# A change to a kernel

A Trainium2 kernel in Tile for eight cores. Each change is traced through the code before it is run; then its result is given, and at the end why.

## The inputs

From the reference program:

~~~python
kernel_name = 'mk_adj_resnorm_d2_adj_512_d5411a'
~~~

The reference program's inputs, by name, type and shape, before any split over the cores:

~~~text
x: bfloat16 [4096, 512]
adj: bfloat16 [4096, 4096]
L0_gnn_Wq: bfloat16 [512, 512]
L0_gnn_bq: bfloat16 [512]
L0_gnn_Wk: bfloat16 [512, 512]
L0_gnn_bk: bfloat16 [512]
L0_gnn_Wv: bfloat16 [512, 512]
L0_gnn_bv: bfloat16 [512]
L1_gnn_W1: bfloat16 [512, 128]
L1_gnn_b1: bfloat16 [128]
L1_gnn_W2: bfloat16 [128, 512]
L1_gnn_b2: bfloat16 [512]
~~~

## The kernel

This version passes the check below.

~~~python
from concourse import mybir
import concourse.bass as bass
from concourse.masks import make_identity
from concourse.dve_ops import TENSOR_ADD_SAT
from concourse.libnrt import PhysicalAddress, get_dma_mask_from_physical, logical_to_physical_core_id
BF = mybir.dt.bfloat16
F32 = mybir.dt.float32
I32 = mybir.dt.int32
ALU = mybir.AluOpType
AF = mybir.ActivationFunctionType
ENG = mybir.EngineType
CORES = ("core_a", "core_b", "hbm")
GROUPS = [list(range(8))]
EPS = 1e-5
HALF_SCALE = 0.5 / 512 ** 0.5
LAG = 10
NM = 32 - LAG
WARM = 6
NS = 30
CLAMP = 35.0
SUM_LO, SUM_HI = 1e-20, 1e30
PARTIES = [(0, (1, 2)), (0, (4, 5, 6)), (0, (3, 7)),
           (1, (0, 1, 2)), (1, (4, 5, 6)), (1, (3, 7)),
           (2, (0, 1, 2, 3, 4, 5, 6)), (2, (7,)),
           (3, (0, 1, 2, 3, 4, 5, 6)), (3, (7,))]
def party(v, rank):
    return [u == v and rank in ranks for u, ranks in PARTIES].index(True)
def input_shard_spec():
    return {"adj": (CORES, None), "L0_gnn_Wk": (None, CORES)}
def kernel(tc, ins, outs):
    nc = tc.nc
    x, adj = ins["x"], ins["adj"]
    out = outs[0]
    with tc.sbuf_pool(name="keep", bufs=1) as keep, tc.psum_pool(name="ps", bufs=8) as ps:
        def bank(shape, dt, name):
            return ps.tile(shape, dt, name=name, tag="bank")
        stage_cm = tc.sbuf_pool(name="stage", bufs=1)
        stage = stage_cm.__enter__()
        wq = keep.tile([128, 4, 512], BF, name="wq", tag="a")
        wk = stage.tile([128, 4, 64], BF, name="wk")
        xo = stage.tile([128, 4, 512], BF, name="xo")
        xs = stage.tile([128, 512], BF, name="xs")
        xq = stage.tile([128, 3, 4, 128], BF, name="xq")
        bq = stage.tile([128, 4], BF, name="bq")
        nc.scalar.dma_start(out=bq[:], in_=ins["L0_gnn_bq"][:].rearrange("(p k) -> p k", k=4))
        pid = nc.scalar.partition_id()
        def x_tiles(p):
            half = nc.s_assert_within(p >> 2, 0, 1)
            quarter = nc.s_assert_within(p & 3, 0, 3)
            v = x[:, :].rearrange("(s q p u) d -> q u p s d", s=4, q=2, u=4)
            return v[bass.ds(half, 1), bass.ds(quarter, 1)].rearrange("q u p s d -> p (q u s) d")
        nc.scalar.dma_start(out=xs[:], in_=x_tiles(pid)[:, 0, :])
        nc.scalar.dma_start(out=xo[:], in_=x[bass.ds(pid * 512, 512), :].rearrange("(p v) d -> p v d", v=4))
        eps = keep.tile([128, 1], F32, name="eps")
        nc.vector.memset(eps[:], EPS)
        e0 = stage.tile([128, 1], F32, name="e0")
        nc.scalar.activation(e0[:], eps[:], AF.Exp)
        nc.sync.dma_start(out=wk[:], in_=ins["L0_gnn_Wk"][:, :].rearrange("(p k) d -> p k d", k=4))
        for k in (0, 2):
            nc.sync.dma_start(out=wq[:, k:k + 2, :], in_=ins["L0_gnn_Wq"][:, :].rearrange("(p k) d -> p k d", k=4)[:, k:k + 2, :])
        ident = keep.tile([128, 128], BF, name="ident")
        make_identity(nc, ident[:])
        ones = keep.tile([128, 128], BF, name="ones")
        nc.vector.memset(ones[:], 1.0)
        warm = stage.tile([128, 512], BF, name="warm", tag="bv_r")
        nc.vector.memset(warm[:], 0.0)
        warm_ps = bank([128, 512], F32, "warm_ps")
        for _ in range(WARM):
            nc.tensor.matmul(warm_ps[:], lhsT=warm[:, 0:128], rhs=warm[:], start=True, stop=True)
        XT = keep.tile([128, 32, 512], BF, name="XT", tag="xt")
        xn = keep.tile([128, 32, 512], BF, name="xn")
        adjT = keep.tile([128, 32, 512], BF, name="adjT")
        PT = keep.tile([128, 32, 512], BF, name="PT")
        acc = keep.tile([128, 2, 512], F32, name="acc")
        nc.gpsimd.memset(acc[:], 0.0)
        qT = keep.tile([128, 4, 512], BF, name="qT")
        xoT = stage.tile([128, 4, 512], BF, name="xoT", tag="c")
        wvt = keep.tile([128, 4, 512], BF, name="wvt")
        w1 = keep.tile([128, 4, 128], BF, name="w1")
        w2 = keep.tile([128, 512], BF, name="w2")
        b1b = keep.tile([128, 128], BF, name="b1b")
        b2b = keep.tile([128, 512], BF, name="b2b")
        xb = keep.tile([128, 4, 512], F32, name="xb")
        sums = keep.tile([128, 4], F32, name="sums")
        rcp = keep.tile([128, 4], F32, name="rcp")
        ob = [keep.tile([128, 4, 128], BF, name=f"ob{v}") for v in range(4)]
        def load_quads(name, src, c0, as_=None):
            if as_ is None:
                as_ = stage.tile([128, 16, 128], BF, name=name, tag="as", bufs=3)
            for a in range(4):
                c1 = c0 + 128 * a
                nc.sync.dma_start(out=as_[32 * a:32 * a + 32],
                                  in_=src[:, c1:c1 + 128].rearrange("(b c) f -> c b f", c=32))
            return as_
        def load_adj(r, as_=None):
            return load_quads(f"as{r}", adj, 512 * r, as_)
        def xcols(t, d):
            return xn[:, t, :].rearrange("p (q u) -> p u q", u=4)[:, d, :]
        def load_xn(r, lo=0, hi=4):
            nc.sync.dma_start(out=xn[:, 4 * r + lo:4 * r + hi, :],
                              in_=x[512 * r:512 * r + 512, :].rearrange("(p v) d -> p v d", v=4)[:, lo:hi, :])
        def spread(dst, u, as_):
            nc.vector.transpose(out=dst.rearrange("p (b c) -> p b c", c=32),
                                in_=as_[:].rearrange("p b (q u) -> p b u q", u=4)[:, :, u, :])
        sends = {}
        def transpose_tile(s, tp=None):
            xm = stage.tile([128, 512], BF, name=f"xm{s}", tag="xm", bufs=2)
            if s == 0:
                for m in range(4):
                    nc.tensor.transpose(tp[:, m, :], xs[:].rearrange("p (q m) -> p m q", m=4)[:, m, :], ident[:])
                nc.scalar.copy(xm[:], tp[:].rearrange("p m q -> p (m q)"))
            else:
                nc.vector.transpose(out=xm[:].rearrange("p (u b c) -> p u b c", u=4, c=32),
                                    in_=xq[:, s - 1].rearrange("p b (q u) -> p u b q", u=4))
            sends[s] = xm
        def send_tile(cc, s):
            inc = cc.remote_dma_broadcast_einops(XT[:, 8 * s:8 * s + 8, :], sends[s][:], remote_sem=cc.sems[s],
                                                 repeat="R p f -> S p R f")
            cc.wait_inc(cc.sems[s], inc, acquire=[XT[:, 8 * s:8 * s + 8, :]])
        def scores(t, name, sp=None, ms=range(4)):
            if sp is None:
                sp = bank([128, 512], F32, name)
            for m in ms:
                nc.tensor.matmul(sp[:], lhsT=XT[:, t, 128 * m:128 * m + 128], rhs=qT[:, m, :], start=(m == 0), stop=(m == 3))
            return sp
        def row_sums(tag):
            sm = bank([128, 4], F32, f"sum_ps{tag}")
            srcs = [acb[:, h, :] for h in range(2)] + [PT[:, t, :] for t in range(NS, 32)]
            for v in range(4):
                for k, a in enumerate(srcs):
                    nc.tensor.matmul(sm[:, v:v + 1], lhsT=a.rearrange("p (q v) -> p v q", v=4)[:, v, :], rhs=ones[:, 0:1],
                                     start=(k == 0), stop=(k == len(srcs) - 1))
            return sm
        ORDER = {ENG.PE, ENG.DVE, ENG.Activation, ENG.SP}
        ms = stage.tile([128, 8, 256], BF, name="ms", tag="b")
        mu = stage.tile([64, 8, 16], BF, name="mu")
        with tc.collective(replica_groups=GROUPS, sems=6, shared_outs=[XT[:], ms[:], mu[:]]) as cc, tc.manual_schedule(engines=ORDER):
            pid_sp = nc.sync.partition_id()
            table = stage.tile([64, 16], BF, name="table")
            nc.vector.reduce_max(table[:], ident[0:64, 0:64].rearrange("p (j u) -> p j u", u=4), axis=mybir.AxisListType.X)
            pick = stage.tile([64, 4], BF, name="pick")
            nc.vector.reduce_max(pick[:], ident[0:64, 0:64].rearrange("p (j u) -> p u j", u=4), axis=mybir.AxisListType.X)
            mine = stage.tile([128, 64, 4], BF, name="mine")
            mine_u = stage.tile([64, 16], BF, name="mine_u")
            mp = [bank([128, 64], F32, f"mp{d}") for d in range(4)]
            for k in range(4):
                for d in range(4):
                    nc.tensor.matmul(mp[d][:], lhsT=wq[:, k, 128 * d:128 * d + 128], rhs=wk[:, k, :],
                                     start=(k == 0), stop=(k == 3))
            up = bank([64, 1], F32, "up")
            for k in range(4):
                nc.tensor.matmul(up[:], lhsT=wk[:, k, :], rhs=bq[:, k:k + 1], start=(k == 0), stop=(k == 3))
            def evac(on_act, dst, src):
                if on_act:
                    nc.scalar.copy(dst, src)
                else:
                    nc.vector.tensor_copy(dst, src)
            for d in range(4):
                evac(d % 2, mine[:, :, d], mp[d][:])
            uc = stage.tile([64, 1], F32, name="uc")
            nc.vector.tensor_copy(uc[:], up[:])
            nc.vector.tensor_scalar(out=mine_u[:], in0=table[:], scalar1=uc[:], scalar2=0.0, op0=ALU.mult, op1=ALU.add)
            inc = cc.remote_dma_broadcast_einops(ms[:], mine[:].rearrange("p i d -> p (i d)"), remote_sem=cc.sems[4], repeat="R p f -> S p R f")
            cc.wait_inc(cc.sems[4], inc, acquire=[ms[:]])
            inc = cc.remote_dma_broadcast_einops(mu[:], mine_u[:], remote_sem=cc.sems[5], repeat="R p f -> S p R f")
            cc.wait_inc(cc.sems[5], inc, acquire=[mu[:]])
            transpose_tile(0, bank([128, 4, 128], BF, "xt_ps0"))
            send_tile(cc, 0)
            as0 = stage.tile([128, 16, 128], BF, name="as0", tag="as", bufs=3)
            nc.gpsimd.tensor_copy(as0[:, 0, 0:1], sends[0][:, 0:1])
            staged = {0: load_adj(0, as0)}
            xt = x_tiles(pid_sp)
            def load_xq(s):
                for a in range(4):
                    nc.sync.dma_start(out=xq[32 * a:32 * a + 32, s - 1],
                                      in_=xt[:, s, 128 * a:128 * a + 128].rearrange("(b c) f -> c b f", c=32))
            load_xq(1)
            load_xn(0, 0, 2)
            staged[1] = load_adj(1)
            load_xn(0, 2, 4)
            u_sb = keep.tile([128, 4], F32, name="u_sb")
            nc.tensor.matmul(warm_ps[:], lhsT=warm[:, 0:128], rhs=warm[:], start=True, stop=True)
            for d in range(4):
                tp = bank([128, 4, 128], BF, f"xot_ps{d}")
                for v in range(4):
                    nc.tensor.transpose(tp[:, v, :], xo[:, v, 128 * d:128 * d + 128], ident[:])
                evac(d % 2 == 0, xoT[:, d, :].rearrange("p (q v) -> p v q", v=4), tp[:])
            qps = [bank([128, 512], F32, f"qp{m}") for m in range(4)]
            def qmm(m, d):
                nc.tensor.matmul(qps[m][:], lhsT=ms[:].rearrange("p r (j m d) -> p m d (r j)", m=4, d=4)[:, m, d], rhs=xoT[:, d, :],
                                 start=(d == 0), stop=(d == 3))
            for d in range(2):
                for m in range(4):
                    qmm(m, d)
            u_ps = bank([128, 4], F32, "u_ps")
            nc.tensor.matmul(u_ps[:], lhsT=mu[:].rearrange("p r j -> p (r j)"), rhs=pick[:], start=True, stop=True)
            nc.vector.tensor_scalar(out=u_sb[:], in0=u_ps[:], scalar1=HALF_SCALE, scalar2=0.0, op0=ALU.mult, op1=ALU.add)
            for m in range(4):
                qmm(m, 2)
                qmm(m, 3)
                if m % 2:
                    nc.scalar.activation(qT[:, m, :], qps[m][:], AF.Identity, bias=u_sb[:, m:m + 1], scale=HALF_SCALE)
                else:
                    nc.vector.tensor_scalar(out=qT[:, m, :], in0=qps[m][:], scalar1=HALF_SCALE, scalar2=u_sb[:, m:m + 1],
                                            op0=ALU.mult, op1=ALU.add)
            OT = None
            done = 0
            for t in range(32):
                r, u = divmod(t, 4)
                if t == 0:
                    spread(adjT[:, 0, :], 0, staged[0])
                    spread(adjT[:, 1, :], 1, staged[0])
                    bvb = stage.tile([128, 512], BF, name="bvb", tag="bv_r")
                if u == 0:
                    if r:
                        load_xn(r)
                    if r in (1, 3):
                        load_xq(2 + r // 2)
                    if r + 2 < 8:
                        staged[r + 2] = load_adj(r + 2)
                    if r == 3:
                        nc.sync.dma_start(out=bvb[:], in_=ins["L0_gnn_bv"][:].partition_broadcast(128))
                        nc.sync.dma_start(out=b2b[:], in_=ins["L1_gnn_b2"][:].partition_broadcast(128))
                        nc.sync.dma_start(out=b1b[:], in_=ins["L1_gnn_b1"][:].partition_broadcast(128))
                    if r == 6:
                        wv = load_quads("wv", ins["L0_gnn_Wv"], 0)
                    if r == 4:
                        nc.sync.dma_start(out=w1[:], in_=ins["L1_gnn_W1"][:, :].rearrange("(k p) d -> p k d", p=128))
                        nc.sync.dma_start(out=w2[:], in_=ins["L1_gnn_W2"][:, :])
                if t == 0:
                    first = [scores(e, f"s{e}", None, range(3)) for e in range(2)]
                    for e in range(2):
                        scores(e, None, first[e], (3,))
                sp = first[t] if t < 2 else scores(t, f"s{t}")
                if u % 2 == 0:
                    T = stage.tile([128, 2, 512], F32, name=f"T{t}", tag="T", bufs=2)
                nc.vector.custom_op(TENSOR_ADD_SAT, out=T[:, u % 2, :], in0=sp[:], in1=adjT[:, t, :], s0=CLAMP, s1=-3e38)
                if t in (1, 9, 17):
                    transpose_tile(1 + t // 8)
                    send_tile(cc, 1 + t // 8)
                for t2 in () if t == 0 else (2, 3) if t == 1 else (t + 2,) if t < 30 else ():
                    spread(adjT[:, t2, :], t2 % 4, staged[t2 // 4])
                if t in (27, 28, 30, 31):
                    u2 = (27, 28, 30, 31).index(t)
                    spread(wvt[:, u2, :], u2, wv)
                if t >= 30:
                    nc.scalar.activation(PT[:, t, :], T[:, u % 2, :], AF.Exp, scale=2.0)
                elif u % 2:
                    nc.scalar.activation(PT[:, t - 1:t + 1, :], T[:], AF.Exp, scale=2.0)
                    if t == NS - 1:
                        acb = stage.tile([128, 2, 512], BF, name="acb", tag="b")
                    if t < NS:
                        nc.gpsimd.tensor_tensor(out=acb[:] if t == NS - 1 else acc[:], in0=acc[:],
                                                in1=PT[:, t - 1:t + 1, :], op=ALU.add)
                if t == 18:
                    for v in range(4):
                        nc.gpsimd.tensor_tensor(out=xb[:, v, :], in0=xo[:, v, :], in1=bvb[:], op=ALU.add)
                if OT is None and t >= 5:
                    OT = [bank([128, 512], F32, f"OT{d}") for d in range(4)]
                if t >= 5:
                    target = min(NM, (2, 2, 4)[t - 5] if t < 8 else 4 + (t - 7) * (NM - 4) // 22)
                    while done < target:
                        for d in range(4):
                            nc.tensor.matmul(OT[d][:], lhsT=xcols(done, d), rhs=PT[:, done, :],
                                             start=(done == 0), stop=(done == NM - 1))
                        done += 1
                if done == NM and t == 29:
                    ots = keep.tile([128, 4, 512], F32, name="ots", tag="a")
                    for d in range(4):
                        if d % 2:
                            nc.vector.tensor_copy(ots[:, d, :], OT[d][:])
                        else:
                            nc.scalar.copy(ots[:, d, :], OT[d][:])
            assert done == NM, done
        def lag_bank(v):
            return bank([128, 4, 128], F32, f"lag{v}")
        def late_av(lp, v, d_range=range(4), t_range=range(NM, 32)):
            for d in d_range:
                for t in t_range:
                    nc.tensor.matmul(lp[:, d, :], lhsT=xcols(t, d),
                                     rhs=PT[:, t, :].rearrange("p (q v) -> p v q", v=4)[:, v, :],
                                     start=(t == NM), stop=(t == 31))
        def join(v, lp):
            nc.vector.tensor_tensor(out=ob[v][:], in0=lp[:], in1=ots[:].rearrange("p d (q v) -> p d v q", v=4)[:, :, v, :],
                                    op=ALU.add)
        with tc.manual_schedule(engines={ENG.PE}):
            lps = [lag_bank(v) for v in range(4)]
            for ts in (range(NM, 30), range(30, 32)):
                for v in range(4):
                    late_av(lps[v], v, (0,), ts)
            sm = row_sums("a")
            nc.vector.tensor_copy(sums[:], sm[:])
            ok = keep.tile([128, 4], BF, name="ok")
            ok2 = keep.tile([128, 4], BF, name="ok2")
            nc.vector.tensor_scalar(out=ok[:], in0=sums[:], scalar1=SUM_LO, scalar2=1.0, op0=ALU.is_ge, op1=ALU.mult)
            nc.vector.scalar_tensor_tensor(out=ok2[:], in0=sums[:], scalar=SUM_HI, in1=ok[:], op0=ALU.is_le, op1=ALU.mult)
            late_av(lps[0], 0, (1, 2, 3))
            join(0, lps[0])
            okp = bank([1, 1], F32, "ok_ps")
            for v in range(4):
                nc.tensor.matmul(okp[:], lhsT=ok2[:, v:v + 1], rhs=ones[:, 0:1], start=(v == 0), stop=(v == 3))
            flag = keep.tile([1, 1], I32, name="flag")
            nc.vector.tensor_scalar(out=flag[:], in0=okp[:], scalar1=511.5, scalar2=1.0, op0=ALU.is_lt, op1=ALU.mult)
            late_av(lps[1], 1, (1, 2, 3))
        bad = nc.values_load(flag[0:1, 0:1], engines=[ENG.PE, ENG.DVE, ENG.Activation, ENG.Pool, ENG.SP], min_val=0, max_val=1)
        with tc.If(bad > 0):
            rm = stage.tile([128, 2, 512], F32, name="rm", tag="T", bufs=2)
            R, mB = rm[:, 0, :], rm[:, 1, :]
            tmp2 = stage.tile([128, 2, 512], F32, name="tmp", tag="T", bufs=2)
            tmp, identf, mk = tmp2[:, 0, :], tmp2[:, 1, 0:128], tmp2[:, 1, 128:129]
            dg = stage.tile([128, 128], BF, name="dg", tag="bv_r")
            def at(tile, t):
                return tile[:, bass.ds(t, 1), :].rearrange("p o q -> p (o q)")
            def shifted(t, name):
                sp = bank([128, 512], F32, name)
                for m in range(4):
                    nc.tensor.matmul(sp[:], lhsT=at(XT, t)[:, 128 * m:128 * m + 128], rhs=qT[:, m, :],
                                     start=(m == 0), stop=(m == 3))
                nc.vector.tensor_tensor(out=tmp, in0=sp[:], in1=at(adjT, t), op=ALU.add)
            nc.vector.tensor_copy(identf, ident[:])
            nc.vector.memset(R, -3e38)
            with tc.For_i(0, 32, 1) as t:
                shifted(t, "f")
                nc.vector.tensor_tensor(out=R, in0=R, in1=tmp, op=ALU.max)
            with tc.For_i(0, 512, 128) as k:
                rp = bank([128, 128], F32, "rp")
                nc.vector.tensor_copy(tmp[:, 0:128], R[:, bass.ds(k, 128)])
                nc.tensor.transpose(rp[:], tmp[:, 0:128], identf)
                nc.vector.reduce_max(mk, rp[:], axis=mybir.AxisListType.X)
                nc.vector.tensor_scalar(out=dg[:], in0=ident[:], scalar1=mk, scalar2=0.0, op0=ALU.mult, op1=ALU.add)
                bpk = bank([128, 128], F32, "bpk")
                nc.tensor.matmul(bpk[:], lhsT=ones[:], rhs=dg[:], start=True, stop=True)
                nc.vector.tensor_copy(mB[:, bass.ds(k, 128)], bpk[:])
            nc.gpsimd.memset(acc[:], 0.0)
            nc.vector.memset(ots[:], 0.0)
            with tc.For_i(0, 32, 1) as t:
                shifted(t, "g")
                nc.vector.tensor_tensor(out=tmp, in0=tmp, in1=mB, op=ALU.subtract)
                nc.scalar.activation(at(PT, t), tmp, AF.Exp, scale=2.0)
                nc.gpsimd.tensor_tensor(out=acc[:, 0, :], in0=acc[:, 0, :], in1=at(PT, t), op=ALU.add)
                for d in range(4):
                    fo = bank([128, 512], F32, f"fo{d}")
                    nc.tensor.matmul(fo[:], lhsT=at(xn, t).rearrange("p (q u) -> p u q", u=4)[:, d, :], rhs=at(PT, t), start=True, stop=True)
                    nc.vector.tensor_tensor(out=ots[:, d, :], in0=ots[:, d, :], in1=fo[:], op=ALU.add)
            nc.vector.tensor_copy(acb[:, 0, :], acc[:, 0, :])
            sm2 = bank([128, 4], F32, "sum_psb")
            for v in range(4):
                nc.tensor.matmul(sm2[:, v:v + 1], lhsT=acb[:, 0, :].rearrange("p (q v) -> p v q", v=4)[:, v, :],
                                 rhs=ones[:, 0:1], start=True, stop=True)
            nc.vector.tensor_copy(sums[:], sm2[:])
            nc.vector.tensor_copy(ob[0][:], ots[:].rearrange("p d (q v) -> p d v q", v=4)[:, :, 0, :])
            for v in range(1, 4):
                nc.vector.memset(lps[v][:], 0.0)
            nc.gpsimd.memset(PT[:, NM:32, :], 0.0)
        nc.vector.reciprocal(rcp[:], sums[:])
        join(1, lps[1])
        stage_cm.__exit__(None, None, None)
        with tc.sbuf_pool(name="late", bufs=1) as late:
            Y = [late.tile([128, 8, 128], BF, name=f"Y{v}") for v in range(4)]
            H = [late.tile([128, 8, 128], BF, name=f"H{v}") for v in range(4)]
            fin_all = keep.tile([128, 4, 8, 512], BF, name="fin", tag="xt")
            fin = [fin_all[:, v] for v in range(4)]
            x1b = [late.tile([128, 512], BF, name=f"x1b{v}") for v in range(4)]
            def stats(z, name, n=2):
                st = late.tile([128, 6], F32, name=f"st{name}", tag="st", bufs=2)
                mv = late.tile([128, 2], F32, name=f"mv{name}", tag=f"mv{name[0]}", bufs=n)
                rstd = late.tile([128, 1], F32, name=f"rs{name}", tag=f"rs{name[0]}", bufs=n)
                nc.vector.bn_stats(out=st[:], in_=z[:])
                nc.vector.bn_aggr(out=mv[:], in_=st[:])
                nc.scalar.activation(rstd[:], mv[:, 1:2], AF.Abs_reciprocal_sqrt, bias=eps[:])
                return mv, rstd
            def project(v):
                wp = bank([128, 512], F32, f"wp{v}")
                for d in range(4):
                    nc.tensor.matmul(wp[:], lhsT=ob[v][:, d, :], rhs=wvt[:, d, :], start=(d == 0), stop=(d == 3))
                return wp
            with tc.collective(replica_groups=GROUPS, sems=18,
                               shared_outs=[t[:] for t in Y + H] + [fin_all[:]]) as cc:
                x1 = [None] * 4
                x1T = [None] * 4
                z, mvs, rstds = [None] * 4, [None] * 4, [None] * 4
                def first_z(v, wp):
                    z[v] = late.tile([128, 512], F32, name=f"z{v}")
                    nc.vector.scalar_tensor_tensor(out=z[v][:], in0=wp[:], scalar=rcp[:, v:v + 1], in1=xb[:, v, :],
                                                   op0=ALU.mult, op1=ALU.add)
                def first_stats(v):
                    mvs[v], rstds[v] = stats(z[v], f"a{v}", 4)
                def first_norm(v):
                    x1[v] = late.tile([128, 512], BF, name=f"x1_{v}", tag="x1", bufs=2)
                    nc.vector.tensor_scalar(out=x1[v][:], in0=z[v][:], scalar1=mvs[v][:, 0:1], scalar2=rstds[v][:],
                                            op0=ALU.subtract, op1=ALU.mult)
                def add_b2(v):
                    nc.vector.tensor_scalar(out=z[v][:], in0=z[v][:], scalar1=mvs[v][:, 0:1], scalar2=rstds[v][:],
                                            op0=ALU.subtract, op1=ALU.mult)
                    nc.vector.tensor_tensor(out=x1b[v][:], in0=z[v][:], in1=b2b[:], op=ALU.add)
                def turn(v):
                    tp = bank([128, 4, 128], BF, f"x1t_ps{v}")
                    for k in range(4):
                        nc.tensor.transpose(tp[:, k, :], x1[v][:, 128 * k:128 * k + 128], ident[:])
                    x1T[v] = late.tile([128, 4, 128], BF, name=f"x1T{v}", tag="x1T", bufs=2)
                    nc.scalar.copy(x1T[v][:], tp[:])
                def send_y(v):
                    yp = bank([128, 128], F32, f"yp{v}")
                    for k in range(4):
                        nc.tensor.matmul(yp[:], lhsT=x1T[v][:, k, :], rhs=w1[:, k, :], start=(k == 0), stop=(k == 3))
                    yb = late.tile([128, 128], BF, name=f"yb{v}")
                    nc.scalar.copy(yb[:], yp[:])
                    inc = cc.remote_dma_broadcast_einops(Y[v][:], yb[:], remote_sem=cc.sems[v], repeat="R p f -> S p R f")
                    cc.wait_inc(cc.sems[v], inc, acquire=[Y[v][:]])
                order = tc.manual_schedule(engines={ENG.PE, ENG.DVE, ENG.Activation})
                order.__enter__()
                first_z(0, project(0))
                first_stats(0)
                late_av(lps[2], 2, (1, 2, 3))
                first_norm(0)
                join(2, lps[2])
                wp1 = project(1)
                turn(0)
                first_z(1, wp1)
                late_av(lps[3], 3, (1, 2))
                send_y(0)
                first_stats(1)
                first_norm(1)
                late_av(lps[3], 3, (3,))
                join(3, lps[3])
                wp2 = project(2)
                turn(1)
                wp3 = project(3)
                send_y(1)
                first_z(2, wp2)
                first_stats(2)
                first_z(3, wp3)
                first_norm(2)
                adjv = adjT[:].rearrange("p t (q v) -> p t v q", v=4)
                hp = [bank([128, 128], F32, f"hp{v}") for v in range(4)]
                def pass1(u, v):
                    if u == 0:
                        nc.tensor.matmul(hp[v][:], lhsT=ident[:], rhs=b1b[:], start=True, stop=False)
                    for r in range(8):
                        nc.tensor.matmul(hp[v][:], lhsT=adjv[:, 4 * r + u, v, :], rhs=Y[u][:, r, :],
                                         start=False, stop=(u == 3 and r == 7))
                    if u == 3:
                        hb = late.tile([128, 128], BF, name=f"hb{v}")
                        nc.scalar.activation(hb[:], hp[v][:], AF.Relu)
                        return cc.remote_dma_broadcast_einops(H[v][:], hb[:], remote_sem=cc.sems[4 + v],
                                                              repeat="R p f -> S p R f")
                for v in range(3):
                    pass1(0, v)
                turn(2)
                first_stats(3)
                first_norm(3)
                pass1(0, 3)
                pass1(1, 0)
                send_y(2)
                turn(3)
                pass1(1, 1)
                pass1(1, 2)
                send_y(3)
                for v in range(4):
                    add_b2(v)
                for u, vs in ((1, (3,)), (2, range(3)), (3, range(3)), (2, (3,)), (3, (3,))):
                    for v in vs:
                        inc = pass1(u, v)
                for v in range(4):
                    cc.wait_inc(cc.sems[4 + v], inc, acquire=[H[v][:]])
                order.__exit__(None, None, None)
                order = tc.manual_schedule(engines={ENG.PE})
                order.__enter__()
                outv = out[:, :].rearrange("(r p v) d -> v p r d", p=128, v=4)
                res = [fin[v][:, 0, :] for v in range(4)]
                op, gp, gb = [None] * 4, [None] * 4, [None] * 4
                def residual(v):
                    op[v] = bank([128, 512], F32, f"op{v}")
                    nc.tensor.matmul(op[v][:], lhsT=ident[:], rhs=x1b[v][:], start=True, stop=False)
                def pass2(u, v, rs=range(8)):
                    if u == 0 and rs[0] == 0:
                        gp[v] = bank([128, 128], F32, f"gp{v}")
                    for r in rs:
                        nc.tensor.matmul(gp[v][:], lhsT=H[u][:, r, :], rhs=adjv[:, 4 * r + u, v, :],
                                         start=(u == 0 and r == 0), stop=(u == 3 and r == 7))
                    if u == 3:
                        gb[v] = late.tile([128, 128], BF, name=f"gb{v}", tag="gb", bufs=2)
                        nc.scalar.copy(gb[v][:], gp[v][:])
                def project2(v):
                    nc.tensor.matmul(op[v][:], lhsT=gb[v][:], rhs=w2[:], start=False, stop=True)
                def finish(v):
                    mv, rstd = stats(op[v], f"b{v}")
                    nc.vector.tensor_scalar(out=res[v], in0=op[v][:], scalar1=mv[:, 0:1], scalar2=rstd[:],
                                            op0=ALU.subtract, op1=ALU.mult)
                    for arm in tc.SwitchCoreId([ENG.Pool, ENG.Activation, ENG.SP], n=128):
                        rank = arm.logical % 8
                        if rank == 0:
                            if v == 0:
                                nc.scalar.dma_start(out=outv[v][:, 0, :], in_=res[v])
                            continue
                        root = int(logical_to_physical_core_id(arm.logical - rank))
                        pa = PhysicalAddress.from_phys(root)
                        cc.remote_dma(fin[v][:, rank, :], res[v], remote_sem=cc.sems[8 + party(v, rank)], pid=pa.pnc,
                                      routing_id=pa.rid,
                                      dma_engine_mask=get_dma_mask_from_physical(int(arm.pa.phys), root))
                for u, v, rs in ((0, 0, range(8)), (0, 1, range(4)), (1, 0, range(8)), (0, 1, range(4, 6)),
                                 (2, 0, range(8)), (3, 0, range(8))):
                    pass2(u, v, rs)
                for v in range(4):
                    residual(v)
                    if v == 0:
                        pass2(0, 1, range(6, 8))
                        pass2(1, 1, range(2))
                    elif v < 3:
                        pass2(0, v + 1, range(4))
                    project2(v)
                    finish(v)
                    if v < 3:
                        for u in range(4):
                            if v or u:
                                pass2(u, v + 1, range((4 if v else 2) if u == (0 if v else 1) else 0, 8))
                order.__exit__(None, None, None)
                for arm in tc.SwitchCoreId([ENG.Pool, ENG.SP], n=128):
                    if arm.logical % 8:
                        continue
                    base = arm.logical
                    root = int(arm.pa.phys)
                    n = {k: bin(get_dma_mask_from_physical(int(logical_to_physical_core_id(base + k)), root)).count("1")
                         for k in range(1, 8)}
                    for v, ranks in PARTIES:
                        a, b = ranks[0], ranks[-1] + 1
                        step = ranks[1] - a if len(ranks) > 1 else 1
                        cc.wait_inc(cc.sems[8 + party(v, a)], sum(n[k] for k in ranks if k),
                                    acquire=[fin[v][:, max(a, 1):b:step, :]])
                        nc.sync.dma_start(out=outv[v][:, a:b:step, :], in_=fin[v][:, a:b:step, :])
~~~

## The check

Each version is built for the chip and then run in the instruction-level simulator with its race detector on. The run must end, and the outputs must be finite and agree with the reference within bounds. A version can fail by a data race, a semaphore race, a deadlock, NaN or inf, wrong values, a read of memory that it has not written, or a refusal by the build. The simulator fills memory that was never written with NaN and refuses most reads of bytes that still belong to an earlier tile. Tile gives a tile its slot at its first write; tiles of one tag take their slots in the order in which the code first writes them, while other ready work may be reordered; a deadlock over slots is found when the kernel is built. The race detector takes semaphore waits and drains, with what follows from them, as order. Queue order serves between TensorE's matmuls and transposes, except in the row-tile case below; on another engine it does not order a compute instruction's write after an earlier compute instruction's read, whatever the distance. It also counts as data races, when nothing orders them, two engines on one PSUM bank and 32-partition quadrant, reads included; two matmuls from different row tiles of one tiling mode into one bank and quadrant; and two Pool instructions in which different Q7 cores both read or both write the same 16 partitions, the cores being counted from each operand's start partition. A wait on an engine's compute instruction covers its earlier compute instructions. Most reads of SBUF or PSUM bytes last written under another tensor's name are refused, padding included.

## Change 1, to the kernel above

~~~diff
--- before.py
+++ after.py
@@ -21,10 +21,11 @@
 SUM_LO, SUM_HI = 1e-20, 1e30
 PARTIES = [(0, (1, 2)), (0, (4, 5, 6)), (0, (3, 7)),
            (1, (0, 1, 2)), (1, (4, 5, 6)), (1, (3, 7)),
-           (2, (0, 1, 2, 3, 4, 5, 6)), (2, (7,)),
+           (2, (0, 1, 2)), (2, (4, 5, 6)), (2, (3, 7)),
            (3, (0, 1, 2, 3, 4, 5, 6)), (3, (7,))]
 def party(v, rank):
-    return [u == v and rank in ranks for u, ranks in PARTIES].index(True)
+    k = [u == v and rank in ranks for u, ranks in PARTIES].index(True)
+    return k if k < 4 else 4 + k
 def input_shard_spec():
     return {"adj": (CORES, None), "L0_gnn_Wk": (None, CORES)}
 def kernel(tc, ins, outs):
@@ -374,7 +375,7 @@
                 for d in range(4):
                     nc.tensor.matmul(wp[:], lhsT=ob[v][:, d, :], rhs=wvt[:, d, :], start=(d == 0), stop=(d == 3))
                 return wp
-            with tc.collective(replica_groups=GROUPS, sems=18,
+            with tc.collective(replica_groups=GROUPS, sems=15,
                                shared_outs=[t[:] for t in Y + H] + [fin_all[:]]) as cc:
                 x1 = [None] * 4
                 x1T = [None] * 4
@@ -495,7 +496,7 @@
                             continue
                         root = int(logical_to_physical_core_id(arm.logical - rank))
                         pa = PhysicalAddress.from_phys(root)
-                        cc.remote_dma(fin[v][:, rank, :], res[v], remote_sem=cc.sems[8 + party(v, rank)], pid=pa.pnc,
+                        cc.remote_dma(fin[v][:, rank, :], res[v], remote_sem=cc.sems[party(v, rank)], pid=pa.pnc,
                                       routing_id=pa.rid,
                                       dma_engine_mask=get_dma_mask_from_physical(int(arm.pa.phys), root))
                 for u, v, rs in ((0, 0, range(8)), (0, 1, range(4)), (1, 0, range(8)), (0, 1, range(4, 6)),
@@ -525,6 +526,6 @@
                     for v, ranks in PARTIES:
                         a, b = ranks[0], ranks[-1] + 1
                         step = ranks[1] - a if len(ranks) > 1 else 1
-                        cc.wait_inc(cc.sems[8 + party(v, a)], sum(n[k] for k in ranks if k),
+                        cc.wait_inc(cc.sems[party(v, a)], sum(n[k] for k in ranks if k),
                                     acquire=[fin[v][:, max(a, 1):b:step, :]])
                         nc.sync.dma_start(out=outv[v][:, a:b:step, :], in_=fin[v][:, a:b:step, :])
~~~

### Trace

1. Hunks in order.
   - `PARTIES`: slice 2 goes from two groups, `(0..6)` and `(7,)`, to `(0,1,2)`, `(4,5,6)`, `(3,7)`. There are now 11 entries instead of 10.
   - `party`: returns the index k for k < 4, otherwise 4 + k.
   - Second collective: `sems=18` becomes `sems=15`.
   - `finish`: `remote_sem` becomes `cc.sems[party(v, rank)]`.
   - Root tail: `wait_inc` uses `cc.sems[party(v, a)]`. No tile, bank, tag or shape changes.

2. Numbering. Slice 0 has k = 0,1,2, giving sems 0,1,2. Slice 1 has k = 3,4,5, giving 3,8,9. Slice 2 has k = 6,7,8, giving 10,11,12. Slice 3 has k = 9,10, giving 13,14. The maximum is 14, inside 15. No two parties share a semaphore, and 4..7 remain with `cc.sems[4 + v]` for H. Sender and root call the same function: (2, rank 2) and (2, a=0) both find k = 6, sem 10; (2,7) and (2,3) both find k = 8, sem 12.

3. Root slices for the new groups. `(0,1,2)`: a=0, b=3, step 1, acquire `1:3`, store `0:3`; the sum is n[1]+n[2], and row 0 is the root's own `res[2]`. `(4,5,6)`: 4:7, sum of three. `(3,7)`: step 4, `3:8:4` gives rows 3 and 7. All eight rows of slice 2 are stored once, and rank 0 itself stores only for `v == 0`. Row 0 of slice 2 is written by DVE in `finish(2)` under the name `fin`, so the store follows it by an ordinary tile dependency.

4. Sems 0..3 now have two uses: `send_y(v)` increments `cc.sems[v]` on every core and waits there; later the ranks' `cc.remote_dma` increments sems 0..3 at the root only. Can a fast rank's fin increment reach the root while the root still waits for Y? That would let a Y wait be met by the wrong increments.

5. First trip, rank 1, v = 0, sem 0. Its `remote_dma` sends `res[0]`, written after `stats(op[0])`; op[0] closes with `project2(0)`, which reads gb[0], copied after `pass2(3, 0)`. That group reads `H[u][:, r, :]` for u = 0..3 and all r, r = 0 being the root's block, behind `wait_inc(cc.sems[4 + v], inc, acquire=[H[v][:]])`.

6. The root's H block: `hb` is written by the Relu only at `u == 3`, from hp[v], which has accumulated `Y[u][:, r, :]` for u = 0,1,2,3. Each Y[u] read is behind the acquire on sem u. So even the root's first H broadcast comes after its four Y waits. The chain is: root's Y waits, root's PE, Relu, H broadcast, rank's H wait, rank's PE, `finish`, fin increment. Every link is a semaphore or a tracked dependency; the full DMA increment stands for landed data, as the Trainium skill's DMA page says. The suspicion of step 4 closes here for all of sems 0..3.

7. Middle and last trips: slice 1 ranks 1,2 use sem 3; `finish(1)` is after `pass2(3, 1)`, with the same H reads. Slice 1 ranks 3..7 and slices 2,3 use 8..14, which have no earlier use in this collective.

8. Can the root's second wait on sem 0 pass on leftover Y counts? `wait_inc` takes an increment, not an absolute value: `wait_inc(cc.sems[...], sum(n[k] ...))`. Read as its name says, the second wait asks for n[1]+n[2] beyond the Y amount already waited for. All Y increments were consumed by the first wait, since it asks for the whole broadcast amount, so none of them can stand in for fin. The bookkeeping inside `wait_inc` is not printed, and its behaviour across several core arms is not either; the printed lines do not show a reset to an absolute threshold.

9. On non-root cores sems 0..3 receive only Y increments from the sends, and the tail skips them by `if arm.logical % 8: continue`. No stray wait remains, and every tail wait has senders: each group contains a nonzero rank.

10. Deadlock by wait order: the root waits slice 0, 1, 2, 3; the senders do not wait on the root after H, so splitting slice 2 only adds one wait. SBUF and PSUM are unchanged.

11. Weighing: no fault was found. The riskiest new access is the reuse of sems 0..3 at the root; the `u == 3` Relu behind all four Y acquires, and `pass2(3, 0)` behind H, order it. The remaining doubt is the unseen counting in `wait_inc`; were it absolute, early stores of fin would be a race. The forecast is a pass.

Verdict before the run: it passes the check (chance of passing: 80 in 100).

### Result

The version passed the check.

## Why change 1 passed

A near version failed with a semaphore race:

~~~text
concourse.bass_interp.WorkerRaceCondition: Worker process crashed during simulation: 1 (exit code 1)
Worker 1 raised bass_rust.SemaphoreRace: core 5 (I-1591) increments semaphore 111:collective_10_88 from 16 to 24 and is ordered neither after PE (I-8806)'s wait for it >= 16 nor after core 0 (I-1314) (incremented it to 2), core 5 (I-1314) (incremented it to 4), core 6 (I-1314) (incremented it to 6), core 3 (I-1314) (incremented it to 8), core 2 (I-1314) (incremented it to 10), core 7 (I-1314) (incremented it to 12), core 4 (I-1314) (incremented it to 14), core 1 (I-1314) (incremented it to 16), which that wait counted: on hardware it may land first and be what that wait saw instead.
~~~

From that version to this one:

~~~diff
--- before.py
+++ after.py
@@ -25,5 +25,6 @@
            (3, (0, 1, 2, 3, 4, 5, 6)), (3, (7,))]
 def party(v, rank):
-    return [u == v and rank in ranks for u, ranks in PARTIES].index(True)
+    k = [u == v and rank in ranks for u, ranks in PARTIES].index(True)
+    return k if k < 4 else 4 + k
 def input_shard_spec():
     return {"adj": (CORES, None), "L0_gnn_Wk": (None, CORES)}
@@ -375,5 +376,5 @@
                     nc.tensor.matmul(wp[:], lhsT=ob[v][:, d, :], rhs=wvt[:, d, :], start=(d == 0), stop=(d == 3))
                 return wp
-            with tc.collective(replica_groups=GROUPS, sems=11,
+            with tc.collective(replica_groups=GROUPS, sems=15,
                                shared_outs=[t[:] for t in Y + H] + [fin_all[:]]) as cc:
                 x1 = [None] * 4
~~~

Reusing `cc.sems[0]` to `cc.sems[3]` is the place where this could most easily have broken: Y counts on them first, the fin sends second. By a fact settled from the tools' source, `wait_inc` as called here only declares a count; the matmuls that read `Y[u]` wait for it. In `pass1` the Relu into `hb` runs at `u == 3`, after reads of all four Y tiles, so the root's H broadcast follows its Y waits. A rank's `finish` follows `pass2(3, v)`, which reads the root's block of H. Each increment on 0 to 3 therefore comes after the root's wait.

`return k if k < 4 else 4 + k` keeps the other parties off 4 to 7, and `sems=15` covers the highest index, 14. The near version returned k itself, so k = 4 to 7 shared slots with `cc.sems[4 + v]`. A rank's H reads show its own H arrived, not that the root's H wait was met. The message shows this: core 5 adds 8, from 16 to 24, unordered with PE's wait for >= 16. Core 5 has k = 1, 4, 7 and 9. Slot 1 is used in the same way in the version that passed, and no matmul waits on slot 9, so the slot is 4 or 7. The rule comes from the message: a remote increment that a `>=` wait does not count must be ordered after that wait, or after the increments which that wait counted.

On a chip. No chip run of this version is shown, and a pass in the simulator leaves that open.

The trace in hindsight. The forecast was right. Steps 5 and 6 decided it, with step 2 keeping 4 to 7 for H.
- Step 4, "increments `cc.sems[v]` on every core and waits there": nothing waits in `send_y`; the `pass1` matmuls reading `Y[v]` do.
- Step 10, "the root waits slice 0, 1, 2, 3": `wait_inc` as called here holds nothing; each store of the acquired fin rows waits.
- Step 3, "rank 0 itself stores only for `v == 0`": true of `finish` only; the tail's root arm stores row 0 of slices 1 to 3.

Step 8 rested on unseen counting. The pass is consistent with its reading, and the near message shows one running count, 16 to 24.

To carry over. When a later remote send reuses a collective's semaphore slot, check for a chain to the sender's increment from the receiver's earlier wait on that slot, or from the increments which that wait counted. A sender having received its own copy of the same broadcast does not supply such a chain.
